# A change to a kernel

A Trainium2 kernel in raw Bass. Each change is traced through the code before it is run; then its result is given, and at the end why.

## The inputs

From the reference program:

~~~python
kernel_name = 'mk_seq_postln_d1_jaxref_r4_fa6ba5'
~~~

The reference program's inputs, by name, type and shape:

~~~text
L0_attn_x: float32 [8, 512, 512]
L0_attn_wq: float32 [512, 2048]
L0_attn_wk: float32 [512, 512]
L0_attn_wv: float32 [512, 512]
L0_attn_wo: float32 [2048, 512]
L0_ffn_gate_w: float32 [8, 512]
L0_ffn_W: float32 [512, 512]
L0_ffn_atoms: float32 [64, 4096]
L0_ffn_expert_atom_weights: float32 [8, 64]
L0_ffn_importance: float32 [8, 4096]
L0_ffn_mask_idx: int32 [4096]
~~~

## The kernel

This version passes the check below. Parts that the changes do not touch are left out, as marked.

~~~python
from contextlib import ExitStack
import concourse.bass as bass
from concourse import mybir
F32 = mybir.dt.float32
F32R = mybir.dt.float32r
BF16 = mybir.dt.bfloat16
I32 = mybir.dt.int32
U32 = mybir.dt.uint32
ALU = mybir.AluOpType
ACT = mybir.ActivationFunctionType
AX = mybir.AxisListType
P = 128
NB, T, DM = 8, 512, 512
H, HKV, HD = 16, 4, 128
G = H // HKV
C = DM // P
TT = T // P
NIT = NB * HKV
NE, NA, NS = 8, 64, 4096
NJ = NS // P
QUAD = 4
NT = NB * TT
# ... lines 23 to 25 left out
CAP = NB * T
ETILES = CAP // P
TILES = (2 * CAP + NE * (P - 1)) // P
GROUP = 4
TURNS = -(-TILES // GROUP)
JT = GROUP * TURNS
# ... lines 32 to 42 left out
class Routing:
    def __init__(self, sb, sem, psum, r_dram, x1_dram, table):
        self.psum, self.r_dram, self.x1_dram, self.table = psum, r_dram, x1_dram, table
        self.product8 = sb("route_product8", [P, 2, NE])
        self.stats = sb("route_stats", [P, 6])
# ... lines 48 to 55 left out
        self.gap = sb("route_gap", [P, 2])
        self.number = sb("route_number", [P, NE])
# ... lines 58 to 62 left out
        self.rank_i = sb("route_rank_i", [P, 2], I32)
        self.tile_i = sb("route_tile_i", [P, 2], I32)
        self.place_i = sb("route_place_i", [P, 2], I32)
# ... lines 66 to 77 stand in the diff
        self.s_var = sem("route_var")
        self.s_rstd_ready = sem("route_rstd_ready")
        self.s_x1_ready = sem("route_x1_ready")
        self.s_x1_out = sem("route_x1_out")
        self.s_gap_ready = sem("route_gap_ready")
        self.s_gap_exp = sem("route_gap_exp")
# ... lines 84 to 87 left out
        self.s_placed = sem("route_placed")
        self.s_token_copied = sem("route_token_copied")
# ... lines 90 to 93 left out
class First:
    def __init__(self, sb, sem):
# ... lines 96 to 102 left out
        self.s_w_in = [sem(f"weight_slot_{j}_loaded") for j in range(1 + G)]
# ... lines 104 to 107 left out
        self.s_xt, self.s_xt_hi, self.s_xt_lo = sem("xT_ready"), sem("xT_hi_ready"), sem("xT_lo_ready")
def build(nc, x, wq, wk, wv, wo, gate_w, w_ffn, atoms, eaw, importance, mask_idx, out):
    r_dram = nc.dram_tensor("attn_residual", (NT - TT, P, DM), F32, kind="Internal").ap()
# ... lines 111 to 117 stand in the diff
    wq_v = wq.rearrange("(c p) n -> p c n", p=P)
    wk_v = wk.rearrange("(c p) n -> p c n", p=P)
    wv_v = wv.rearrange("(c p) n -> p c n", p=P)
    wo_v = wo.rearrange("(h p) n -> p h n", p=P)
    with ExitStack() as top:
        def sem(name):
            return top.enter_context(nc.semaphore(name))
        ident = top.enter_context(nc.sbuf_tensor("ident", [P, P], F32))
# ... lines 126 to 128 left out
        psum = top.enter_context(nc.psum_tensor("psum", [P, 8, 512], F32))
# ... lines 130 to 133 left out
        s_passed = sem("waits_passed")
        def sb(name, shape, dt=F32):
            return top.enter_context(nc.sbuf_tensor(name, shape, dt))
        R = Routing(sb, sem, psum, r_dram, x1_dram, table)
        y_acc = top.enter_context(nc.sbuf_tensor("y_acc", [P, TT, DM], F32))
        with ExitStack() as early:
            def early_sb(name, shape, dt=F32):
                return early.enter_context(nc.sbuf_tensor(name, shape, dt))
            F = First(early_sb, sem)
            R.place_early(early_sb)
            expert_entries(nc, sem, psum, ident, ident_bf, causal_bf, lower, upper, ones, R, F, row_i, entry_sum, d_dram,
                           x_rows, wq_v, wk_v, wv_v, gate_w, w_ffn, atoms, eaw, importance, mask_idx)
            attention(nc, sem, s_passed, psum, ident, ident_bf, causal_bf, upper, ones, R, F, row_i, entry_sum, y_acc, x_rows,
                      r_store, d_dram, wq_v, wk_v, wo_v)
        experts(nc, sem, s_passed, psum, ident, upper, ones, R, y_acc, gate_w, d_dram, y_dram)
        combine(nc, sem, s_passed, R, y_dram, out_rows)
def route_load(sp, R, tt, row):
    wait_apart(sp, R.s_x1_out, 16 * (tt + 1), R.passed)
    wait_apart(sp, R.s_ranks_read, tt + 1, R.passed)
    sp.dma_start(R.rows[:], row).then_inc(R.s_rows_in, 16)
def route_store(sp, R, tt, row):
    wait_apart(sp, R.s_x1_ready, tt + 1, R.passed)
    sp.dma_start(row, R.rows[:]).then_inc(R.s_x1_out, 16)
def route_rstd(pool, R, tt):
    wait_apart(pool, R.s_var, tt + 1, R.passed)
# ... lines 159 to 170 stand in the diff
def route_ranks(pe, R, tt, upper, ones, bank):
    pe.wait_ge(R.s_chosen_ready, tt + 1)
    pe.wait_ge(R.s_ranks_read, tt + 1)
# ... lines 174 to 176 left out
def route_step(dve, R, tt, k, ins):
    ins.then_inc(R.s_chain, 1)
    wait_apart(dve, R.s_chain, tt * CHAIN + k, R.passed)
def route_variance(dve, R, tt):
# ... lines 181 to 183 left out
    dve.tensor_scalar(R.var_eps[:], R.mean_var[:, 1:2], EPS, None, ALU.add).then_inc(R.s_var, 1)
def route_normalize(dve, R, tt):
    dve.wait_ge(R.s_rstd_ready, tt + 1)
    dve.tensor_scalar(R.rows[:], R.rows[:], R.mean_var[:, 0:1], R.rstd[:], ALU.subtract, ALU.mult).then_inc(R.s_x1_ready, 1)
    dve.wait_ge(R.s_x1_ready, tt + 1)
def route_logits(dve, R, tt, experts):
    for e in experts:
        dve.tensor_tensor_reduce(R.product[:, e % 2], R.rows[:], R.gate[:, e], 1.0, 0.0, ALU.mult, ALU.add,
                                 R.logits[:, e:e + 1]).then_inc(R.s_chain, 1)
        if e:
            wait_apart(dve, R.s_chain, tt * CHAIN + 2 + e, R.passed)
def route_choose(dve, R, tt):
    step = lambda k, ins: route_step(dve, R, tt, k, ins)
    wait_apart(dve, R.s_chain, tt * CHAIN + 10, R.passed)
    step(11, dve.tensor_scalar(R.clipped[:], R.logits[:], 50.0, -50.0, ALU.min, ALU.max))
    step(12, dve.max(R.best[:], R.clipped[:]))
    dve.tensor_tensor(R.gap[:, 0:1], R.best[:, 1:2], R.best[:, 0:1], ALU.subtract).then_inc(R.s_gap_ready, 1)
    step(13, dve.max_index(R.best_at[:], R.best[:], R.clipped[:]))
    step(14, dve.tensor_copy(R.expert[:], R.best_at[:, 0:2]))
    for k in range(2):
        last = dve.tensor_scalar(R.chosen[:, k], R.number[:], R.expert[:, k:k + 1], None, ALU.is_equal)
    step(15, last)
    dve.tensor_tensor(R.chosen[:, 2], R.chosen[:, 0], R.chosen[:, 1], ALU.add).then_inc(R.s_chosen_ready, 1)
    dve.tensor_copy(R.experts[:, :, bass.ds(tt, 1)].rearrange("p k a -> p (k a)"), R.expert[:])
# ... lines 208 to 215 stand in the diff
    dve.tensor_copy(R.ranks[:], R.psum[:, bank, 0:NE]).then_inc(R.s_ranks_read, 1)
    wait_apart(dve, R.s_ranks_read, tt + 2, R.passed)
    step(18, dve.tensor_tensor(R.counts[:], R.counts[:], R.chosen[:, 2], ALU.add))
    for k in range(2):
        step(19 + k, dve.tensor_tensor_reduce(R.product8[:, k], R.ranks[:], R.chosen[:, k], 1.0, 0.0, ALU.mult, ALU.add,
# ... lines 221 to 227 left out
    dve.wait_ge(R.s_placed, 32 * (tt + 1))
    dve.tensor_tensor(R.place_tile[:], R.tile_f[:], R.place_i[:], ALU.add).then_inc(R.s_place_ready, 1)
# ... lines 230 to 232 left out
def split_slot(pool, F, j, k, passed):
    pool_round(pool, F.w_hi[:, j], F.w_raw[:, j]).then_inc(F.s_pool_step, 1)
    wait_apart(pool, F.s_pool_step, k + 1, passed)
    pool.tensor_tensor(F.w_lo[:, j], F.w_raw[:, j], F.w_hi[:, j].bitcast(F32), ALU.subtract).then_inc(F.s_w_split, 1)
def high_xT(act, F, psum, b, chunks):
    for c in chunks:
        act.wait_ge(F.s_xt, b * C + c + 1)
        act.copy(F.xT_hi[:, c], psum[:, (BANK_A, BANK_C)[c % 2], :]).then_inc(F.s_xt_hi, 1)
# ... lines 241 to 253 left out
def expert_entries(nc, sem, psum, ident, ident_bf, causal_bf, lower, upper, ones, R, F, row_i, entry_sum, d_dram, x_rows,
                   wq_v, wk_v, wv_v, gate_w, w_ffn, atoms, eaw, importance, mask_idx):
    with ExitStack() as ctx:
        def sb(name, shape, dt=F32):
            return ctx.enter_context(nc.sbuf_tensor(name, shape, dt))
        idx_i, idx_r_i, idx_c_i = sb("idx_i", [P, NJ], I32), sb("idx_r_i", [P, NJ], I32), sb("idx_c_i", [P, NJ], I32)
        idx_f, row_f, dup, gap_f = sb("idx_f", [P, NJ]), sb("row_f", [P, NJ]), sb("dup", [P, NJ]), sb("gap_f", [P, NJ])
# ... lines 261 to 267 stand in the diff
        atoms_sb, imp_sb = sb("atoms_sb", [NA, NS]), sb("imp_sb", [NE, NS])
        w_sb, wT = sb("w_sb", [P, TT, DM]), sb("wT", [P, C, DM])
        fill_sb = sb("fill_sb", [P, 2, DM * NE])
        s_const_step, s_const = sem("consts_step"), sem("consts_ready")
# ... lines 272 to 277 left out
        s_wT_pe, s_wT = sem("w_ffn_turned"), sem("w_ffnT_ready")
# ... lines 279 to 299 left out
        def _(pool):
            pool.dma_start(idx_i[:], mask_idx.rearrange("(p j) -> p j", p=P)).then_inc(s_idx_in, 16)
            pool.dma_start(eaw_sb[:], eaw).then_inc(s_eaw_in, 16)
            pool.dma_start(R.gate[:].rearrange("p e d -> p (e d)"),
                           gate_w.rearrange("e d -> (e d)").unsqueeze(0).broadcast_to([P, NE * DM])).then_inc(s_gate_in, 16)
            pool.memset(ident[:], 0.0).then_inc(s_const_step, 1)
# ... lines 306 to 313 left out
            pool.affine_select(out=ident[:], in_=ident[:], compare_op=ALU.not_equal, fill=1.0, base=0,
                               pattern=[[-1, P]], channel_multiplier=1).then_inc(s_const, 1)
            pool.affine_select(out=causal_bf[:], in_=causal_bf[:], compare_op=ALU.is_ge, fill=MASKED, base=0,
                               pattern=[[-1, P]], channel_multiplier=1).then_inc(s_const, 1)
            pool.affine_select(out=lower[:], in_=lower[:], compare_op=ALU.is_gt, fill=0.0, base=0,
                               pattern=[[-1, P]], channel_multiplier=1).then_inc(s_const, 1)
# ... lines 320 to 323 left out
            pool.iota(spare_i[:], pattern=[[0, 1]], base=DM * DM, channel_multiplier=1).then_inc(s_const, 1)
            pool.wait_ge(s_const, 4)
            pool.tensor_copy(ident_bf[:], ident[:]).then_inc(s_const, 1)
            pool.tensor_copy(R.number[:], number_i[:])
            halves = R.table.rearrange("(h p n) a -> h p (n a)", h=2, p=P // 2)
            for half in range(2):
                pool.dma_start(halves[half], zeros_i[0:P // 2]).then_inc(R.s_placed, 16)
            for c in range(C):
                pool.wait_ge(s_wT, c + 1)
                if c >= 2:
                    pool.wait_ge(s_fill_out[c % 2], 16)
                pool_round(pool, fill_sb[:, c % 2].rearrange("p (r e) -> p r e", e=NE),
                                 wT[:, c, :].unsqueeze(2).broadcast_to([P, DM, NE])).then_inc(s_fill, 1)
# ... lines 337 to 340 left out
            pool.wait_ge(R.s_placed, 32)
        @block.tensor
        def _(pe):
            pe.wait_ge(s_const, 5)
# ... lines 345 to 350 left out
            pe.transpose(psum[0:NA, 5, 64:64 + NE], eaw_e[:], ident[0:NE, 0:NE]).then_inc(s_mixT_pe, 1)
# ... lines 352 to 365 left out
            pe.wait_ge(s_wT, C)
# ... lines 367 to 384 left out
        def _(act):
# ... lines 386 to 388 left out
            act.activation(entry[:].rearrange("p j e -> p (j e)"), psum[:, 4, 0:NJ * NE], ACT.Exp,
                           scale=-1.0).then_inc(s_imp_e, 1)
            high_xT(act, F, psum, 0, range(C))
            act.wait_ge(F.s_wv_in, 16)
            act.copy(F.wv_hi[:], F.wo_raw[:, 0:C, :]).then_inc(F.s_wv_hi, 1)
        @block.vector
        def _(dve):
            chain = 0
            def after(ins):
                nonlocal chain
                chain += 1
                ins.then_inc(s_chain, 1)
                dve.wait_ge(s_chain, chain)
# ... lines 402 to 408 left out
            dve.tensor_scalar(idx_r_i[:], idx_i[:], SHIFT, None, ALU.logical_shift_right)
            after(dve.tensor_scalar(idx_c_i[:], idx_i[:], DM - 1, SHIFT, ALU.bitwise_and, ALU.logical_shift_left))
            dve.wait_ge(s_exp, 1)
# ... lines 412 to 420 stand in the diff
            after(dve.tensor_copy(spare_f[:], spare_i[:]))
            dve.tensor_scalar(gap_f[:], row_f[:], -1.0, spare_f[:, 0:1], ALU.mult, ALU.add).then_inc(s_gap, 1)
            flat = entry[:].rearrange("p j e -> p (j e)")
            dve.wait_ge(s_imp_e, 1)
            after(dve.tensor_scalar(flat, flat, 1.0, None, ALU.add))
            after(dve.reciprocal(flat, flat))
            low_xT(dve, F, psum, 0, range(C))
            dve.wait_ge(s_mixed, 1)
            dve.tensor_tensor(flat, psum[:, 6, 0:NJ * NE], flat, ALU.mult).then_inc(s_entry, 1)
# ... lines 430 to 432 left out
            for q in range(NJ // QUAD):
# ... lines 434 to 442 left out
                dve.tensor_tensor(same_lower[:, q % 2], same[:, q % 2], lower[:].unsqueeze(1).broadcast_to([P, QUAD, P]),
                                  ALU.mult).then_inc(s_same_lower, 1)
# ... lines 445 to 454 left out
def wait_apart(eng, semaphore, count, passed):
    eng.wait_ge(semaphore, count)
    eng.sem_inc(passed, 1)
# ... lines 458 to 470 left out
def attention(nc, sem, s_passed, psum, ident, ident_bf, causal_bf, upper, ones, R, F, row_i, entry_sum, y_acc, x_rows, r_store,
              d_dram, wq_v, wk_v, wo_v):
    with ExitStack() as ctx:
        def sb(name, shape, dt=F32):
            return ctx.enter_context(nc.sbuf_tensor(name, shape, dt))
# ... lines 476 to 490 left out
        row_now = sb("row_now", [P, 1], I32)
        entry_now = sb("entry_now", [P, NE])
        s_wo_in = [sem(f"wo_head_{h}_loaded") for h in range(G)]
# ... lines 494 to 498 left out
        s_norm = sem("probs_normalized")
# ... lines 500 to 508 left out
        s_y, s_y_acc = sem("y_tiles_ready"), sem("y_tiles_added")
# ... lines 510 to 512 left out
        def _(sp):
# ... lines 514 to 525 left out
            def iteration(b, g, it, kind, route):
                if route:
                    wait_apart(sp, s_r_out, 16 * b, s_passed)
# ... lines 529 to 542 left out
                if kind == "batch":
                    wait_apart(sp, s_y_acc, TT + (it + 1) * TT, s_passed)
                    sp.dma_start(r_store[bass.ds(b, 1)].rearrange("a p t d -> (a p) t d"), y_acc[:]).then_inc(s_r_out, 16)
                    wait_apart(sp, s_seed, b + 2, s_passed)
                    wait_apart(sp, s_xt, (b + 2) * C, s_passed)
                    sp.dma_start(x_in[:], x_rows[bass.ds(next_batch(b), 1)].rearrange("a p t d -> (a p) t d")).then_inc(s_x_in, 16)
# ... lines 549 to 553 left out
            sp.wait_ge(R.s_x1_out, 16 * (NT - TT + 1))
        @block.gpsimd
        def _(pool):
            def split_v(g, k):
                src = v_raw[:, :, bass.ds(g * HD, HD)]
                pool.tensor_copy(v_hi[:], src).then_inc(s_pool_step, 1)
                wait_apart(pool, s_pool_step, k + 1, s_passed)
                pool.tensor_tensor(v_lo[:], src, v_hi[:].bitcast(F32), ALU.subtract).then_inc(s_vg, 1)
            def split_wo(h, it, k):
                wait_apart(pool, s_wo_in[h], 16 * (it + 1), s_passed)
                pool_round(pool, wo_hi[:, h], wo_raw[:, h]).then_inc(s_pool_step, 1)
                wait_apart(pool, s_pool_step, k + 1, s_passed)
                pool.tensor_tensor(wo_lo[:, h], wo_raw[:, h], wo_hi[:, h].bitcast(F32), ALU.subtract).then_inc(s_wo, 1)
            def normalize(n, buf):
                wait_apart(pool, s_inv, n + 1, s_passed)
# ... lines 569 to 572 left out
                last.then_inc(s_norm, 1)
            def slot(it_next, j, k):
                wait_apart(pool, s_w_in[j], 16 * (it_next + 1), s_passed)
                if j == 0:
                    wait_apart(pool, s_k, it_next, s_passed)
                else:
                    wait_apart(pool, s_q, (it_next - 1) * G + j, s_passed)
# ... lines 580 to 586 left out
            STEPS = 1 + G + 1 + G
# ... lines 588 to 782 left out
        def _(act):
# ... lines 784 to 795 left out
            def pT(n, units):
                for u in units:
                    a, z = UNIT[u]
                    act.wait_ge(s_pt, 3 * n + u + 1)
                    act.copy(pT_hi[:, a:z], psum[:, BANKS_PT[u], 0:z - a]).then_inc(s_pt_hi, 1)
# ... lines 801 to 808 left out
            def kT(it):
                act.wait_ge(s_k, it + 1)
                act.copy(kT_hi[:], psum[:, BANK_A, :]).then_inc(s_k_hi, 1)
            def oT(n, h):
                act.wait_ge(s_o, n + 1)
                act.copy(oT_hi[:, h], psum[:, BANK_B, :]).then_inc(s_o_hi, 1)
            def v(b):
                for t in range(TT):
                    act.wait_ge(s_v, b * TT + t + 1)
                    act.copy(v_raw[:, t], psum[:, (BANK_C, BANK_B)[t % 2], :]).then_inc(s_v_raw, 1)
# ... lines 819 to 856 left out
        def _(dve):
# ... lines 858 to 865 left out
            def inverse(n, buf):
                dve.wait_ge(s_exp, 3 * n + 3)
                dve.reciprocal(row_inv[:, buf], row_sum[:, buf]).then_inc(s_inv, 1)
# ... lines 869 to 883 left out
            def qT(n, buf):
                dve.wait_ge(s_q_hi, n + 1)
                dve.scalar_tensor_tensor(out=qT_lo[:, buf], in0=psum[:, BANK_A, :], scalar=SCALE,
                                         in1=qT_hi[:, buf].bitcast(F32), op0=ALU.mult, op1=ALU.subtract).then_inc(s_q_lo, 1)
# ... lines 888 to 893 left out
            def add_rows(it, t):
                dve.wait_ge(s_y, it * TT + t + 1)
                dve.tensor_tensor(y_acc[:, t], psum[:, (BANK_C, BANK_B)[t % 2], :], y_acc[:, t], ALU.add).then_inc(s_y_acc, 1)
# ... lines 897 to 951 left out
def experts(nc, sem, s_passed, psum, ident, upper, ones, R, rows, gate_w, d_dram, y_dram):
    LAST = NT - TT
    with ExitStack() as ctx:
        def sb(name, shape, dt=F32):
            return ctx.enter_context(nc.sbuf_tensor(name, shape, dt))
        d_hi, d_lo = sb("d_hi", [P, C, NE, DM], F32R), sb("d_lo", [P, C, NE, DM], F32R)
        STAGES = 3
# ... lines 959 to 965 stand in the diff
        tile_expert, tile_start, tile_step = sb("tile_expert", [P, JT]), sb("tile_start", [P, JT]), sb("tile_step", [P, JT])
        tile_expert_i, tile_number_i = sb("tile_expert_i", [P, JT], I32), sb("tile_number_i", [P, JT], I32)
        behind, behind_tiles = sb("behind", [P, NE, JT]), sb("behind_tiles", [P, NE, JT])
        row, row_step = sb("row", [P, 2 * NT]), sb("row_step", [P, 2 * NT])
        gate_rows, gateT = sb("gate_rows", [NE, DM]), sb("gateT", [P, C, NE])
        x1T, logitsT = sb("x1T", [P, C, TT * P]), sb("logitsT", [NE, TT * P])
        stats, mean_var, var_eps = sb("last_stats", [P, TT, 6]), sb("last_mean_var", [P, TT, 2]), sb("last_var_eps", [P, TT])
        rstd, halves = sb("last_rstd", [P, TT]), sb("minus_halves", [P, TT])
        clipped, best = sb("last_clipped", [P, TT, NE]), sb("last_best", [P, TT, 8])
        best_at, gap, share_sum = sb("last_best_at", [P, TT, 8], U32), sb("last_gap", [P, 2, TT]), sb("last_share_sum", [P, TT])
        expert, chosen = sb("last_expert", [P, TT, 2]), sb("last_chosen", [P, 3, TT, NE])
        before = sb("chosen_before", [P, TT + 1, NE])
        ranks, rank, product8 = sb("last_ranks", [P, TT, NE]), sb("last_rank", [P, TT, 2]), sb("last_product8", [P, TT, 2, NE])
        rank_i, tile_i, place_i = sb("last_rank_i", [P, TT, 2], I32), sb("last_tile_i", [P, TT, 2], I32), sb("last_place_i", [P, TT, 2], I32)
        tile_f, place_tile = sb("last_tile_f", [P, TT, 2]), sb("last_place_tile", [P, TT, 2], I32)
        s_d_in = [sem(f"d_stage_{k}_loaded") for k in range(STAGES)]
        s_d_hi, s_d_lo, s_d_lo_pool = sem("d_hi_ready"), sem("d_lo_ready"), sem("d_lo_pool_ready")
# ... lines 983 to 989 stand in the diff
        s_y_out = [sem(f"expert_rows_{k}_stored") for k in range(GROUP)]
        s_gate_in, s_var, s_rstd, s_x1, s_x1_out = (sem("gate_rows_loaded"), sem("last_variances_ready"),
# ... lines 992 to 994 left out
        s_gap, s_gap_exp = sem("last_gaps_ready"), sem("last_gaps_exped")
        s_chosen, s_ranked, s_place, s_halves = (sem("last_chosen_ready"), sem("last_ranks_ready"),
# ... lines 997 to 1005 left out
        def _(sp):
            sp.dma_start(gate_rows[:], gate_w).then_inc(s_gate_in, 16)
            weights = d_dram[0:DM * DM, :].rearrange("(c p h r) e -> c h p (r e)", c=C, p=P, h=2)
            for q in range(PARTS):
# ... lines 1010 to 1012 left out
                sp.dma_start(stage[:, q % STAGES], weights[q // 2, q % 2]).then_inc(s_d_in[q % STAGES], 16)
                if q == 3:
# ... lines 1015 to 1021 stand in the diff
                    sp.dma_start(y_dram[bass.ds((i * GROUP + k) * P, P), :], y_rows[:, k]).then_inc(s_y_out[k], 16)
            for k in range(GROUP):
                sp.wait_ge(s_y_out[k], 16 * (TURNS + 1))
        @block.gpsimd
        def _(pool):
# ... lines 1027 to 1031 left out
            for q in range(PARTS):
# ... lines 1033 to 1036 left out
                if q == PARTS // 2 - 1:
                    pool.wait_ge(s_place, 1)
                    for t in range(TT):
# ... lines 1040 to 1046 stand in the diff
            pool.wait_ge(s_tiles, 1)
            with pool.Fori(0, TURNS) as i:
                for k in range(GROUP):
# ... lines 1050 to 1056 stand in the diff
                                            ).then_inc(s_tok_in[k], 16)
        @block.tensor
        def _(pe):
            pe.wait_ge(s_gate_in, 16)
            for c in range(C):
                last = pe.transpose(psum[:, 1, c * NE:(c + 1) * NE], gate_rows[:, c * P:(c + 1) * P], ident[0:NE, 0:NE])
            last.then_inc(s_gate, 1)
            pe.wait_ge(s_x1, TT)
# ... lines 1065 to 1077 left out
            pe.wait_ge(s_chosen, 2)
# ... lines 1079 to 1090 left out
            def multiply(j, k):
# ... lines 1092 to 1100 left out
                last.then_inc(s_y, 1)
# ... lines 1102 to 1114 left out
        def _(act):
            for q in range(PARTS):
                act.wait_ge(s_d_in[q % STAGES], 16 * (q // STAGES + 1))
                for e in range(NE):
                    act.copy(place(d_hi, q, e), part(q, e)).then_inc(s_d_hi, 1)
                if q == 0:
                    for c in range(C):
                        act.wait_ge(s_x1T_pe, c + 1)
                        act.copy(x1T[:, c], psum[:, 4 + c, :]).then_inc(s_x1T, 1)
                if q == 2:
                    act.wait_ge(s_gap, 1)
                    act.activation(gap[:, 1], gap[:, 0], ACT.Exp).then_inc(s_gap_exp, 1)
            def high(j, k):
                act.wait_ge(s_turn, GROUP + j + 1)
                act.copy(xT_hi[:, k % 2].rearrange("p c n -> p (c n)"), psum[:, 2 + k % 2, :]).then_inc(s_hi, 1)
            def turn_of_loop(i, more):
                for k in range(GROUP):
                    j = i * GROUP + k
                    if k < GROUP - 1 or more:
# ... lines 1134 to 1140 stand in the diff
            turn_of_loop(TURNS - 1, False)
        @block.vector
        def _(dve):
            steps = 0
            def after(ins):
                nonlocal steps
                steps += 1
                ins.then_inc(s_step, 1)
                dve.wait_ge(s_step, steps)
            for k in range(GROUP):
                dve.memset(row[:, k:k + 1], 0.0).then_inc(s_y_out[k], 16)
            dve.memset(row_step[:], 0.0).then_inc(s_turn, GROUP)
# ... lines 1153 to 1158 left out
            dve.tensor_scalar(var_eps[:], mean_var[:, :, 1], EPS, None, ALU.add).then_inc(s_var, 1)
            dve.wait_ge(s_rstd, 1)
            for t in range(TT):
                dve.tensor_scalar(rows[:, t], rows[:, t], mean_var[:, t, 0:1], rstd[:, t:t + 1], ALU.subtract,
                                  ALU.mult).then_inc(s_x1, 1)
            dve.wait_ge(s_x1, TT)
# ... lines 1165 to 1181 left out
            dve.tensor_tensor(gap[:, 0], best[:, :, 1], best[:, :, 0], ALU.subtract).then_inc(s_gap, 1)
# ... lines 1183 to 1186 left out
            for t in range(TT):
                for k in range(2):
                    last = dve.tensor_scalar(chosen[:, k, t], R.number[:], expert[:, t, k:k + 1], None, ALU.is_equal)
            after(last)
            after(dve.tensor_tensor(chosen[:, 2], chosen[:, 0], chosen[:, 1], ALU.add))
            after(dve.tensor_copy(before[:, 0], R.counts[:]))
            for t in range(TT):
                after(dve.tensor_tensor(before[:, t + 1], before[:, t], chosen[:, 2, t], ALU.add))
            dve.tensor_copy(share_sum[:], gap[:, 0]).then_inc(s_chosen, 2)
# ... lines 1196 to 1201 stand in the diff
                for k in range(2):
                    last = dve.tensor_tensor_reduce(product8[:, t, k], ranks[:, t], chosen[:, k, t], 1.0, 0.0, ALU.mult,
                                                    ALU.add, rank[:, t, k:k + 1])
# ... lines 1205 to 1208 left out
            after(dve.scalar_tensor_tensor(out=tile_f[:], in0=expert[:], scalar=float(ETILES), in1=tile_i[:],
                                           op0=ALU.mult, op1=ALU.add))
            dve.tensor_tensor(place_tile[:], tile_f[:], place_i[:], ALU.add).then_inc(s_place, 1)
# ... lines 1212 to 1222 stand in the diff
            after(dve.tensor_scalar(tiles_i[:], counts_i[:], P_SHIFT, None, ALU.logical_shift_right))
            after(dve.tensor_copy(tiles[:], tiles_i[:]))
            after(dve.tensor_copy(ends[:, 0:1], tiles[:, 0:1]))
            for e in range(1, NE):
                after(dve.tensor_tensor(ends[:, e:e + 1], ends[:, e - 1:e], tiles[:, e:e + 1], ALU.add))
# ... lines 1228 to 1233 left out
            dve.tensor_tensor(behind_tiles[:], behind[:], tiles[:].unsqueeze(2).broadcast_to([P, NE, JT]),
                              ALU.mult).then_inc(s_behind, 1)
            after(dve.tensor_reduce(tile_expert[:], behind[:].rearrange("p e j -> p j e"), AX.X, ALU.add))
            dve.wait_ge(s_behind, 1)
            after(dve.tensor_reduce(tile_start[:], behind_tiles[:].rearrange("p e j -> p j e"), AX.X, ALU.add))
            lows(6)
            after(dve.tensor_scalar(tile_expert[:], tile_expert[:], float(NE - 1), None, ALU.min))
            after(dve.tensor_tensor(tile_step[:], tile_at[:], tile_start[:], ALU.subtract))
            after(dve.tensor_scalar(tile_step[:], tile_step[:], float(ETILES - 1), None, ALU.min))
            after(dve.scalar_tensor_tensor(out=tile_number_i[:], in0=tile_expert[:], scalar=float(ETILES),
# ... lines 1244 to 1251 stand in the diff
                for k in range(GROUP):
                    low(i * GROUP + k, k)
            flat = R.experts[:].rearrange("p k t -> p (k t)")
            after(dve.tensor_scalar(starts[:], starts[:], float(P), None, ALU.mult))
            after(dve.tensor_copy(row[:], R.all_ranks[:].rearrange("p k t -> p (k t)")))
            for e in range(NE):
                after(dve.tensor_scalar(row_step[:], flat, float(e), starts[:, e:e + 1], ALU.is_equal, ALU.mult))
                after(dve.tensor_tensor(row[:], row[:], row_step[:], ALU.add))
            after(dve.tensor_copy(R.row_i[:], row[:]))
def combine(nc, sem, s_passed, R, y_dram, out_rows):
    BUF = 4
    PAIRS = NT // 2
    OUTER = PAIRS // BUF
# ... lines 1265 to 1304 stand in the diff
        def _(pool):
            def gather(u, k):
                wait_apart(pool, s_used, 2 * u + 2, s_passed)
                for c in range(2):
                    pool.tensor_copy(row_now[:, k, c], R.row_i[:, bass.ds(c * NT + u * 2, 2)]).then_inc(s_row_now, 1)
                wait_apart(pool, s_row_now, 2 * u + 2, s_passed)
                for t in range(2):
                    for c, y in enumerate((y0, y1)):
                        pool.indirect_dma_start(out=y[:, k, t], out_offset=None, in_=y_dram,
                                                in_offset=bass.IndirectOffsetOnAxis(ap=row_now[:, k, c, t:t + 1], axis=0)
                                                ).then_inc(s_y[k], 16)
            def rstd_of(u, k):
                wait_apart(pool, s_var, u + 1, s_passed)
                pool.tensor_tensor(rstd[:, k], var_eps[:, k], halves[:], ALU.pow).then_inc(s_rstd, 1)
            def pairs(i, more):
                for k in range(BUF):
                    if k < BUF - 3 or more:
                        gather(i * BUF + k + 3, (k + 3) % BUF)
                    rstd_of(i * BUF + k, k)
# ... lines 1324 to 1326 left out
                gather(k, k)
            with pool.Fori(0, OUTER - 1) as i:
                pairs(i, True)
# ... lines 1330 to 1396 stand in the diff
                        total(u + 1, 0, i + 1)
                    shift_of(u, k)
            with dve.Fori(0, OUTER - 1) as i:
                pairs(i, True)
            pairs(OUTER - 1, False)
# ... lines 1402 to 1422 left out
~~~

## The check

Each version is built for the chip and then run in the instruction-level simulator with its race detector on. The run must end, and the outputs must be finite and agree with the reference within bounds. A version can fail by a data race, a semaphore race, a deadlock, NaN or inf, wrong values, a read of memory that it has not written, or a refusal by the build. The simulator fills memory that was never written with NaN and refuses most reads of bytes that still belong to an earlier tile.

## Change 1, to the kernel above

~~~diff
--- before.py
+++ after.py
@@ -66,12 +66,11 @@
         self.tile_f = sb("route_tile_f", [P, 2])
         self.place_tile = sb("route_place_tile", [P, 2], I32)
         self.tokens = sb("route_tokens", [P, NT], I32)
-        self.token_now = sb("route_token_now", [P, 1], I32)
+        self.slot = sb("route_slot", [P, 2, 2], I32)
         self.share_sum = sb("route_share_sum", [P, 1])
         self.row_i = sb("route_row_i", [P, 2 * NT], I32)
         self.experts = sb("route_experts", [P, 2, NT])
         self.all_ranks = sb("route_all_ranks", [P, 2, NT])
-        self.shares = sb("route_shares", [P, 2, NT])
         self.passed = sem("route_waits_passed")
         self.s_rows_in = sem("route_rows_in")
         self.s_chain = sem("route_chain")
@@ -111,7 +110,7 @@
     d_dram = nc.dram_tensor("expert_weights", (DM * DM + P, NE), F32, kind="Internal").ap()
     x_rows = x.rearrange("b (t p) d -> b p t d", p=P)
     x1_dram = nc.dram_tensor("x1", (NT * P, DM), F32, kind="Internal").ap()
-    table = nc.dram_tensor("expert_tokens", (NE * CAP, 1), I32, kind="Internal").ap()
+    table = nc.dram_tensor("expert_slots", (NE * CAP, 2), I32, kind="Internal").ap()
     y_dram = nc.dram_tensor("expert_rows", (JT * P, DM), F32, kind="Internal").ap()
     r_store = r_dram.rearrange("(b t) p d -> b p t d", t=TT)
     out_rows = out.rearrange("b (t p) d -> (b t) p d", p=P)
@@ -159,12 +158,13 @@
     pool.tensor_tensor(R.rstd[:], R.var_eps[:], R.minus_half[:], ALU.pow).then_inc(R.s_rstd_ready, 1)
 def route_place(pool, R, tt):
     wait_apart(pool, R.s_placed, 32 * (tt + 1), R.passed)
-    pool.tensor_copy(R.token_now[:], R.tokens[:, bass.ds(tt, 1)]).then_inc(R.s_token_copied, 1)
-    wait_apart(pool, R.s_token_copied, tt + 1, R.passed)
+    for k in range(2):
+        pool.tensor_copy(R.slot[:, k, 0:1], R.tokens[:, bass.ds(tt, 1)]).then_inc(R.s_token_copied, 1)
+    wait_apart(pool, R.s_token_copied, 2 * tt + 2, R.passed)
     wait_apart(pool, R.s_place_ready, tt + 1, R.passed)
     for k in range(2):
         pool.indirect_dma_start(out=R.table, out_offset=bass.IndirectOffsetOnAxis(ap=R.place_tile[:, k:k + 1], axis=0),
-                                in_=R.token_now[:], in_offset=None).then_inc(R.s_placed, 16)
+                                in_=R.slot[:, k], in_offset=None).then_inc(R.s_placed, 16)
 def route_exp(act, R, tt):
     act.wait_ge(R.s_gap_ready, tt + 1)
     act.activation(R.gap[:, 1:2], R.gap[:, 0:1], ACT.Exp).then_inc(R.s_gap_exp, 1)
@@ -208,8 +208,9 @@
     dve.wait_ge(R.s_gap_exp, tt + 1)
     step(16, dve.tensor_scalar(R.share_sum[:], R.gap[:, 1:2], 1.0, None, ALU.add))
     step(17, dve.reciprocal(R.share_sum[:], R.share_sum[:]))
-    dve.tensor_copy(R.shares[:, 0, bass.ds(tt, 1)], R.share_sum[:])
-    dve.tensor_tensor(R.shares[:, 1, bass.ds(tt, 1)], R.share_sum[:], R.gap[:, 1:2], ALU.mult)
+    dve.wait_ge(R.s_placed, 32 * (tt + 1))
+    dve.tensor_copy(R.slot[:, 0, 1:2].bitcast(F32), R.share_sum[:])
+    dve.tensor_tensor(R.slot[:, 1, 1:2].bitcast(F32), R.share_sum[:], R.gap[:, 1:2], ALU.mult)
 def route_locate(dve, R, tt, bank):
     step = lambda k, ins: route_step(dve, R, tt, k, ins)
     dve.wait_ge(R.s_ranked, tt + 1)
@@ -261,7 +262,7 @@
         spare_i, spare_f = sb("spare_i", [P, 1], I32), sb("spare_f", [P, 1])
         entry = sb("entry", [P, NJ, NE])
         same, same_lower = sb("same", [P, 2, QUAD, P]), sb("same_lower", [P, 2, QUAD, P])
-        zeros_i = sb("zeros_i", [P, NE * ETILES], I32)
+        zeros_i = sb("zeros_i", [P, 2 * NE * ETILES], I32)
         number_i = sb("number_i", [P, NE], I32)
         small = sb("small", [NE, 4])
         eaw_sb, eaw_e, eawT = sb("eaw_sb", [NE, NA]), sb("eaw_e", [NE, NA]), sb("eawT", [NA, NE])
@@ -412,9 +413,14 @@
             after(dve.reciprocal(small[:, 2:3], small[:, 1:2]))
             dve.tensor_scalar(eaw_e[:], eaw_e[:], small[:, 2:3], None, ALU.mult).then_inc(s_mix, 1)
             after(dve.tensor_tensor(row_f[:], idx_r_i[:], idx_c_i[:], ALU.add))
+            dve.wait_ge(s_const, 1)
             for c in range(C):
                 dve.wait_ge(s_wT_pe, c + 1)
-                dve.tensor_copy(wT[:, c], psum[:, c, :]).then_inc(s_wT, 1)
+                if c:
+                    dve.tensor_copy(wT[:, c, 0:c * P], psum[:, c, 0:c * P])
+                if c < C - 1:
+                    dve.tensor_copy(wT[:, c, (c + 1) * P:], psum[:, c, (c + 1) * P:])
+                dve.tensor_tensor(wT[:, c, c * P:(c + 1) * P], psum[:, c, c * P:(c + 1) * P], ident[:], ALU.add).then_inc(s_wT, 1)
             dve.wait_ge(s_mixT_pe, 1)
             dve.tensor_copy(eawT[:], psum[0:NA, 5, 64:64 + NE]).then_inc(s_mixT, 1)
             dve.wait_ge(s_const, 4)
@@ -959,7 +965,8 @@
         stage = sb("stage", [P, STAGES, DM * NE // 2])
         token_rows, y_rows = stage[:, 0].rearrange("p (k d) -> p k d", d=DM), stage[:, 1].rearrange("p (k d) -> p k d", d=DM)
         xT_hi, xT_lo = sb("tokT_hi", [P, 2, C, P], F32R), sb("tokT_lo", [P, 2, C, P], F32R)
-        token_ids, ids_now = sb("token_ids", [P, NE * ETILES], I32), sb("ids_now", [P, GROUP], I32)
+        slots, ids_now = sb("slots", [P, NE * ETILES, 2], I32), sb("ids_now", [P, GROUP], I32)
+        share_now, last_slot = sb("share_now", [P, GROUP]), sb("last_slot", [P, TT, 2, 2], I32)
         tile_at_i, tile_at = sb("tile_at_i", [P, JT], I32), sb("tile_at", [P, JT])
         counts_i, tiles_i, tiles = sb("counts_i", [P, NE], I32), sb("tiles_i", [P, NE], I32), sb("tiles", [P, NE])
         ends, starts = sb("ends", [P, NE]), sb("starts", [P, NE])
@@ -983,7 +990,7 @@
         s_ids_in, s_tile_at, s_counts, s_tiles = (sem("token_ids_loaded"), sem("tile_numbers_ready"),
                                                   sem("expert_counts_ready"), sem("expert_tiles_ready"))
         s_step, s_behind = sem("dve_step_experts"), sem("behind_ready")
-        s_ids_now = sem("ids_copied")
+        s_ids_now, s_share_now = sem("ids_copied"), sem("shares_copied")
         s_tok_in = [sem(f"token_rows_{k}_loaded") for k in range(GROUP)]
         s_turn, s_hi, s_lo = sem("tokens_turned"), sem("tokT_hi_ready"), sem("tokT_lo_ready")
         s_y, s_y_sb = sem("expert_rows_ready"), sem("expert_rows_copied")
@@ -1015,7 +1022,7 @@
                     sp.wait_ge(s_x1, TT)
                     sp.dma_start(R.x1_dram[LAST * P:, :].rearrange("(t p) d -> p t d", p=P), rows[:]).then_inc(s_x1_out, 16)
             sp.wait_ge(R.s_placed, 32 * (NT + 1))
-            sp.dma_start(token_ids[:], R.table.rearrange("(p n) a -> p (n a)", p=P)).then_inc(s_ids_in, 16)
+            sp.dma_start(slots[:].rearrange("p n a -> p (n a)"), R.table.rearrange("(p n) a -> p (n a)", p=P)).then_inc(s_ids_in, 16)
             with sp.Fori(0, TURNS) as i:
                 for k in range(GROUP):
                     wait_apart(sp, s_y_sb, i * GROUP + k + 1, s_passed)
@@ -1040,7 +1047,7 @@
                         for k in range(2):
                             pool.indirect_dma_start(
                                 out=R.table, out_offset=bass.IndirectOffsetOnAxis(ap=place_tile[:, t, k:k + 1], axis=0),
-                                in_=R.tokens[:, LAST + t:LAST + t + 1], in_offset=None).then_inc(R.s_placed, 16)
+                                in_=last_slot[:, t, k], in_offset=None).then_inc(R.s_placed, 16)
             pool.wait_ge(s_ids_in, 16)
             pool.wait_ge(s_x1_out, 16)
             pool.wait_ge(s_d_lo, sum(DVE_E))
@@ -1050,7 +1057,7 @@
                     j = i * GROUP + k
                     number = pool.value_load(tile_number_i[0:1, bass.ds(j, 1)], min_val=0, max_val=NE * ETILES - 1)
                     wait_apart(pool, s_turn, j + 1, s_passed)
-                    pool.tensor_copy(ids_now[:, k:k + 1], token_ids[:, bass.ds(number, 1)]).then_inc(s_ids_now, 1)
+                    pool.tensor_copy(ids_now[:, k:k + 1], slots[:, bass.ds(number, 1), 0]).then_inc(s_ids_now, 1)
                     wait_apart(pool, s_ids_now, j + 1, s_passed)
                     pool.indirect_dma_start(out=token_rows[:, k], out_offset=None, in_=R.x1_dram,
                                             in_offset=bass.IndirectOffsetOnAxis(ap=ids_now[:, k:k + 1], axis=0)
@@ -1134,7 +1141,8 @@
                         high(j + 1, (k + 1) % GROUP)
                     act.wait_ge(s_y, j + 1)
                     act.wait_ge(s_y_out[k], 16 * (i + 1))
-                    act.copy(y_rows[:, k], psum[:, 4 + k, :]).then_inc(s_y_sb, 1)
+                    act.wait_ge(s_share_now, j + 1)
+                    act.activation(y_rows[:, k], psum[:, 4 + k, :], ACT.Copy, scale=share_now[:, k:k + 1]).then_inc(s_y_sb, 1)
             high(0, 0)
             with act.Fori(0, TURNS - 1) as i:
                 turn_of_loop(i, True)
@@ -1196,6 +1204,14 @@
             for k in range(2):
                 dve.tensor_copy(R.experts[:, k, LAST:NT], expert[:, :, k])
             lows(2)
+            dve.wait_ge(s_gap_exp, 1)
+            dve.wait_ge(s_chosen, 2)
+            after(dve.tensor_scalar(share_sum[:], gap[:, 1], 1.0, None, ALU.add))
+            after(dve.reciprocal(share_sum[:], share_sum[:]))
+            dve.tensor_copy(last_slot[:, :, 0, 1].bitcast(F32), share_sum[:])
+            dve.tensor_tensor(last_slot[:, :, 1, 1].bitcast(F32), share_sum[:], gap[:, 1], ALU.mult)
+            for k in range(2):
+                dve.tensor_copy(last_slot[:, :, k, 0], R.tokens[:, LAST:NT])
             dve.wait_ge(s_ranked, 1)
             after(dve.tensor_copy(ranks[:].rearrange("p t e -> p (t e)"), psum[:, 0, 0:TT * NE]))
             for t in range(TT):
@@ -1212,11 +1228,6 @@
             for k in range(2):
                 dve.tensor_copy(R.all_ranks[:, k, LAST:NT], rank[:, :, k])
             lows(3)
-            dve.wait_ge(s_gap_exp, 1)
-            after(dve.tensor_scalar(share_sum[:], gap[:, 1], 1.0, None, ALU.add))
-            after(dve.reciprocal(share_sum[:], share_sum[:]))
-            dve.tensor_copy(R.shares[:, 0, LAST:NT], share_sum[:])
-            dve.tensor_tensor(R.shares[:, 1, LAST:NT], share_sum[:], gap[:, 1], ALU.mult)
             lows(4)
             dve.wait_ge(s_counts, 1)
             after(dve.tensor_scalar(counts_i[:], psum[:, 1, 0:NE], float(P - 1), None, ALU.add))
@@ -1244,8 +1255,11 @@
                                            in1=tile_step[:], op0=ALU.mult, op1=ALU.add))
             dve.tensor_copy(tile_expert_i[:], tile_expert[:]).then_inc(s_tiles, 1)
             lows(7)
+            dve.wait_ge(s_ids_in, 16)
             def low(j, k):
+                number = dve.value_load(tile_number_i[0:1, bass.ds(j, 1)], min_val=0, max_val=NE * ETILES - 1)
                 dve.wait_ge(s_hi, j + 1)
+                dve.tensor_copy(share_now[:, k:k + 1], slots[:, bass.ds(number, 1), 1].bitcast(F32)).then_inc(s_share_now, 1)
                 dve.tensor_tensor(xT_lo[:, k % 2].rearrange("p c n -> p (c n)"), psum[:, 2 + k % 2, :],
                                   xT_hi[:, k % 2].rearrange("p c n -> p (c n)").bitcast(F32), ALU.subtract).then_inc(s_lo, 1)
             with dve.Fori(0, TURNS) as i:
@@ -1265,40 +1279,28 @@
     with ExitStack() as ctx:
         def sb(name, shape, dt=F32):
             return ctx.enter_context(nc.sbuf_tensor(name, shape, dt))
-        x1, y0, y1 = sb("c_x1", [P, BUF, 2, DM]), sb("c_y0", [P, BUF, 2, DM]), sb("c_y1", [P, BUF, 2, DM])
-        first, z, y_out = sb("c_first", [P, BUF, 2, DM]), sb("c_z", [P, BUF, 2, DM]), sb("c_out", [P, BUF, 2, DM])
-        row_now, share = sb("c_row_now", [P, BUF, 2, 2], I32), sb("c_share", [P, BUF, 2, 2])
+        y0, y1 = sb("c_y0", [P, BUF, 2, DM]), sb("c_y1", [P, BUF, 2, DM])
+        z, y_out = sb("c_z", [P, BUF, 2, DM]), sb("c_out", [P, BUF, 2, DM])
+        row_now = sb("c_row_now", [P, BUF, 2, 2], I32)
         stats, mean_var, var_eps = sb("c_stats", [P, 2, 2, 6]), sb("c_mean_var", [P, BUF, 2, 2]), sb("c_var_eps", [P, BUF, 2])
         rstd, shift = sb("c_rstd", [P, BUF, 2]), sb("c_shift", [P, BUF, 2])
         halves = sb("c_minus_half", [P, 2])
-        s_x1 = [sem(f"c_x1_{k}_loaded") for k in range(BUF)]
         s_y = [sem(f"c_rows_{k}_loaded") for k in range(BUF)]
-        s_row_now, s_used, s_share, s_first = sem("c_row_copied"), sem("c_rows_used"), sem("c_share_ready"), sem("c_first_ready")
+        s_row_now, s_used = sem("c_row_copied"), sem("c_rows_used")
         s_step, s_var, s_rstd, s_shift, s_norm = (sem("c_step"), sem("c_var_ready"), sem("c_rstd_ready"),
                                                   sem("c_shift_ready"), sem("c_normalized"))
         s_out = [sem(f"c_out_{k}_stored") for k in range(BUF)]
         s_halves = sem("c_minus_half_ready")
         block = ctx.enter_context(nc.Block())
-        x1_pairs = R.x1_dram.rearrange("(u t p) d -> u p t d", t=2, p=P)
         out_pairs = out_rows.rearrange("(u t) p d -> u p t d", t=2)
         @block.sync
         def _(sp):
-            def load(u, k):
-                wait_apart(sp, s_used, 2 * u + 2, s_passed)
-                sp.dma_start(x1[:, k], x1_pairs[bass.ds(u, 1)].rearrange("a p t d -> (a p) t d")).then_inc(s_x1[k], 16)
             def store(u, k):
-                wait_apart(sp, s_norm, 2 * u + 2, s_passed)
+                wait_apart(sp, s_norm, 2 * (BUF + u) + 2, s_passed)
                 sp.dma_start(out_pairs[bass.ds(u, 1)].rearrange("a p t d -> (a p) t d"), y_out[:, k]).then_inc(s_out[k], 16)
-            for k in range(2):
-                load(k, k)
-            def pairs(i, more):
+            with sp.Fori(0, OUTER) as i:
                 for k in range(BUF):
-                    if k < BUF - 2 or more:
-                        load(i * BUF + k + 2, (k + 2) % BUF)
                     store(i * BUF + k, k)
-            with sp.Fori(0, OUTER - 1) as i:
-                pairs(i, True)
-            pairs(OUTER - 1, False)
             for k in range(BUF):
                 sp.wait_ge(s_out[k], 16 * (OUTER + 1))
         @block.gpsimd
@@ -1330,67 +1332,44 @@
             pairs(OUTER - 1, False)
         @block.scalar
         def _(act):
-            def weigh(u, k, i):
-                act.wait_ge(s_share, u + 1)
-                act.wait_ge(s_y[k], 64 * (i + 1))
-                for t in range(2):
-                    act.activation(first[:, k, t], y0[:, k, t], ACT.Copy, scale=share[:, k, 0, t:t + 1]).then_inc(s_first, 1)
             def normalize(u, k, i):
                 act.wait_ge(s_shift, 2 * u + 2)
                 act.wait_ge(s_out[k], 16 * (i + 1))
                 for t in range(2):
                     act.activation(y_out[:, k, t], z[:, k, t], ACT.Identity, bias=shift[:, k, t:t + 1],
                                    scale=rstd[:, k, t:t + 1]).then_inc(s_norm, 1)
-            weigh(0, 0, 0)
-            weigh(1, 1, 0)
-            def pairs(i, more):
+            with act.Fori(0, OUTER) as i:
                 for k in range(BUF):
-                    if k < BUF - 2:
-                        weigh(i * BUF + k + 2, k + 2, i)
-                    elif more:
-                        weigh(i * BUF + k + 2, k + 2 - BUF, i + 1)
                     normalize(i * BUF + k, k, i)
-            with act.Fori(0, OUTER - 1) as i:
-                pairs(i, True)
-            pairs(OUTER - 1, False)
         @block.vector
         def _(dve):
-            STEPS = 6
-            def shares(u, k):
-                dve.tensor_copy(share[:, k], R.shares[:, :, bass.ds(u * 2, 2)]).then_inc(s_share, 1)
+            STEPS = 4
             def total(u, k, i):
-                dve.wait_ge(s_x1[k], 16 * (i + 1))
+                wait_apart(dve, s_y[k], 64 * (i + 1), s_passed)
+                wait_apart(dve, s_norm, 2 * u + 2, s_passed)
                 for t in range(2):
-                    dve.wait_ge(s_first, 2 * u + t + 1)
-                    dve.tensor_tensor(first[:, k, t], first[:, k, t], x1[:, k, t], ALU.add).then_inc(s_step, 1)
-                for t in range(2):
-                    wait_apart(dve, s_step, STEPS * u + 1 + t, s_passed)
-                    dve.scalar_tensor_tensor(out=z[:, k, t], in0=y1[:, k, t], scalar=share[:, k, 1, t:t + 1], in1=first[:, k, t],
-                                             op0=ALU.mult, op1=ALU.add).then_inc(s_used, 1)
+                    dve.tensor_tensor(z[:, k, t], y0[:, k, t], y1[:, k, t], ALU.add).then_inc(s_used, 1)
                 for t in range(2):
                     wait_apart(dve, s_used, 2 * (BUF + u) + t + 1, s_passed)
                     dve.bn_stats(stats[:, k % 2, t], z[:, k, t]).then_inc(s_step, 1)
                 for t in range(2):
-                    wait_apart(dve, s_step, STEPS * u + 3 + t, s_passed)
+                    wait_apart(dve, s_step, STEPS * u + 1 + t, s_passed)
                     dve.bn_aggr(mean_var[:, k, t], stats[:, k % 2, t]).then_inc(s_step, 1)
-                wait_apart(dve, s_step, STEPS * u + 6, s_passed)
+                wait_apart(dve, s_step, STEPS * u + 4, s_passed)
                 dve.tensor_scalar(var_eps[:, k], mean_var[:, k, :, 1], EPS, None, ALU.add).then_inc(s_var, 1)
             def shift_of(u, k):
                 dve.wait_ge(s_rstd, u + 1)
                 for t in range(2):
                     dve.scalar_tensor_tensor(out=shift[:, k, t:t + 1], in0=mean_var[:, k, t, 0:1], scalar=-1.0,
                                              in1=rstd[:, k, t:t + 1], op0=ALU.mult, op1=ALU.mult).then_inc(s_shift, 1)
-            dve.memset(x1[:, 0], 0.0).then_inc(s_used, 2 * BUF)
+            dve.memset(stats[:], 0.0).then_inc(s_used, 2 * BUF)
+            dve.memset(shift[:], 0.0).then_inc(s_norm, 2 * BUF)
             for k in range(BUF):
                 dve.memset(y_out[:, k, 0, 0:1], 0.0).then_inc(s_out[k], 16)
-            for k in range(2):
-                shares(k, k)
             total(0, 0, 0)
             def pairs(i, more):
                 for k in range(BUF):
                     u = i * BUF + k
-                    if k < BUF - 2 or more:
-                        shares(u + 2, (k + 2) % BUF)
                     if k < BUF - 1:
                         total(u + 1, k + 1, i)
                     elif more:
~~~

### Trace

1. The diff by hunk:
   - Routing: `token_now` becomes `slot` [P,2,2] I32, and `shares` goes.
   - `table` is (NE*CAP, 2).
   - `route_place`: two token copies and [P,2] payloads; `s_token_copied` waited at 2tt+2.
   - `route_choose`: shares go to `R.slot[:, k, 1:2]` after `s_placed`.
   - `zeros_i` is doubled.
   - `wT` gains `ident` on the diagonal blocks, banks 0..3.
   - `experts`: `slots`, `share_now`, `last_slot`, `s_share_now`; shares computed earlier; `low` loads a number and a share; ACT scales `y_rows`.
   - `combine`: x1, first and share removed; `total` is y0+y1; `s_norm` seeded by 8; STEPS 4.

2. Table layout. CAP=4096, ETILES=32, so the table has 32768 rows. `halves` gives n=256, (n a)=512 per partition on 64 partitions; `zeros_i[0:64]` is 2*8*32=512 wide. They match. `slots` [P,256,2] flattened is 512, matching "(p n) a -> p (n a)". Row p*256+n has its token at column 0 and its share at 1. The `zeros_i` memset is left out.

3. Can a slot be overwritten while a scatter reads it? Zero fill makes `s_placed` 32 and each tile adds 32. For tt=0 DVE waits 32; for tt=1, 64, meaning both scatters of tile 0 landed; for tt=27, 896. Pool's token copies follow its own wait at the same count. Both writers are behind the earlier readers.

4. Does the scatter see the shares? DVE writes them after step 17, then later issues the instruction with `s_place_ready`. VectorE is strict FIFO, and `step(18)` onward also waits between. Pool waits `s_place_ready` tt+1. Token copies: two per tile, 2tt+2 exactly. The bitcast keeps four bytes, so no conversion occurs. DVE and Pool write different words.

5. Could the new DVE wait deadlock? `route_choose(tt)` needs place(tt-1), which needs `s_place_ready` tt, given by locate(tt-1), earlier on DVE. Pool's place among its other waits is left out, so only the printed chain can be checked; it has no cycle.

6. Identity. `weights` reads d_dram index (c*P+p)*DM+n, so `wT[p,c,n]` is input c*P+p, output n. Adding `ident` at columns c*P..(c+1)*P adds exactly I. c=0 writes 128:512 and block 0; c=3 writes 0:384 and block 3; middle trips write three parts. The last op carries `s_wT`, in DVE order. One PSUM and one SBUF input, both from partition 0, are legal. Result: y = x1(D+I), and s0+s1=1, so s0*y0+s1*y1 contains x1 once. Whether the entry scatter adds or replaces at masked diagonal positions stands in left-out lines. The hi/lo split keeps the remainder of values near 1.

7. Is `ident` ready? Printed `s_const` increments are ident, causal, lower, spare: 4, agreeing with `pool.wait_ge(s_const, 4)`; ident_bf makes 5, as PE waits. Count 1 is ident. PE's transposes, behind count 5, also precede `s_wT_pe`.

8. Last-tile shares. `share_sum` had a dummy copy incrementing `s_chosen` by 2; DVE waits 2 before rewriting it. `s_gap_exp` comes from ACT after part q=2, which needs stages 0 to 2 (first-use slots) and `s_x1T_pe`, and after `s_gap`, which DVE gives earlier. None of these needs `lows(3)`, so moving the wait earlier adds no printed cycle. `last_slot[:, :, 0, 1]` is [P,4], as are `share_sum`, `gap[:,1]` and `R.tokens[:, 28:32]`. All are issued before `s_place`, which Pool awaits. Total placed: 32*(28+1)+8*16=1056=32*33, what SP waits for.

9. `low`. `tile_number_i` was written inside `after`, so the register load reads finished data. `slots` is covered by `dve.wait_ge(s_ids_in, 16)`; SP's load needs Pool's scatters at q=3, which need `s_place`, already given. No cycle.

10. Can `share_now[:, k]` be overwritten under ACT? ACT order is high(j+1), activation(j). For j=4, DVE waits `s_hi` 5, from high(4), issued in turn j=3 after activation 2, hence after activation 0. For j=71 activation 69 is done, while slot 3 was last read at 67. ACT waits `s_share_now` j+1. The share op precedes `s_lo` on DVE, so PE's `s_y` cannot wait on a missing share. ACT.Copy with a [P,1] scale is legal. Empty slots have token 0 and share 0, hence finite.

11. Combine buffers. Removed waits: `s_x1`, `s_share`, `s_first`, all for removed buffers. Gather(u) waits `s_used` 2u+2: u=3 takes the seeded 8, u=4 needs 10, both adds of u=0. So y0, y1 and `row_now` are free. z reuse: total(u) waits `s_norm` 2u+2; u=4 needs 10 = 8 + normalize(0); u=15 needs 32 = 8+24, normalize(11). This also protects `shift` and, through `s_var`, `rstd`.

12. Seeds. `stats` memset gives 8 to `s_used`; bn_stats waits at least 9. `shift` memset gives 8 to `s_norm`; total(0) waits 2, hence its completion. ACT can increment `s_norm` only after `s_shift`, from a later DVE op, so no ACT increment can replace the seed. SP stores at 2*(4+u)+2: u=0 needs 10, u=15 needs 40 = 8+32.

13. Steps: stats are 4u+1, 4u+2 and aggr waits those; aggr gives 4u+3, 4u+4 and `var_eps` waits 4u+4. `s_y[k]` gets 64 per use. On the final trip k=3 skips total. Total(u+1) needs normalize(u-3), whose shift_of is earlier on DVE. No deadlock.

14. Space: `experts` grows by about 1.1 KiB and entries by 1 KiB; routing shrinks. A total cannot be formed. Six semaphores leave and one arrives.

15. No printed line yields a fault. The riskiest new access is the DVE write of `share_now[:, k]` against ACT's earlier read, closed by `dve.wait_ge(s_hi, j + 1)`; in attention, it is the share write into `R.slot`, closed by the `s_placed` wait. Remaining doubt lies in the hidden entry scatter and Pool order. The forecast is a pass.

Verdict before the run: it passes the check (chance of passing: 80 in 100).

### Result

The version passed the check. It also gave the right result on a Trainium2 chip.

## Why change 1 passed

A near version failed with a data race:

~~~text
RaceCondition: Single-core race (core 0)
WRITE(last_share_sum) without proper synchronization with prior op WRITE(last_share_sum) which is DVE instruction #2844, but this WRITE is only synchronized with DVE instructions through #2843.
Prior Instruction I-7794 : DVE TensorCopy out=[dt.float32@last_share_sum_set:[[4, 128], [1, 4]]] in=[dt.float32@last_gap_set:[[8, 128], [1, 4]]]  update:S[last_chosen_ready]+=2
[cut]
~~~

From that version to this one:

~~~diff
--- before.py
+++ after.py
@@ -1206,4 +1206,5 @@
             lows(2)
             dve.wait_ge(s_gap_exp, 1)
+            dve.wait_ge(s_chosen, 2)
             after(dve.tensor_scalar(share_sum[:], gap[:, 1], 1.0, None, ALU.add))
             after(dve.reciprocal(share_sum[:], share_sum[:]))
@@ -1296,5 +1297,5 @@
         def _(sp):
             def store(u, k):
-                wait_apart(sp, s_norm, 2 * u + 2, s_passed)
+                wait_apart(sp, s_norm, 2 * (BUF + u) + 2, s_passed)
                 sp.dma_start(out_pairs[bass.ds(u, 1)].rearrange("a p t d -> (a p) t d"), y_out[:, k]).then_inc(s_out[k], 16)
             with sp.Fori(0, OUTER) as i:
@@ -1345,5 +1346,6 @@
             STEPS = 4
             def total(u, k, i):
-                dve.wait_ge(s_y[k], 64 * (i + 1))
+                wait_apart(dve, s_y[k], 64 * (i + 1), s_passed)
+                wait_apart(dve, s_norm, 2 * u + 2, s_passed)
                 for t in range(2):
                     dve.tensor_tensor(z[:, k, t], y0[:, k, t], y1[:, k, t], ALU.add).then_inc(s_used, 1)
@@ -1362,4 +1364,5 @@
                                              in1=rstd[:, k, t:t + 1], op0=ALU.mult, op1=ALU.mult).then_inc(s_shift, 1)
             dve.memset(stats[:], 0.0).then_inc(s_used, 2 * BUF)
+            dve.memset(shift[:], 0.0).then_inc(s_norm, 2 * BUF)
             for k in range(BUF):
                 dve.memset(y_out[:, k, 0, 0:1], 0.0).then_inc(s_out[k], 16)
~~~

The easiest break was in `experts`, where the share computation moved up. `dve.tensor_copy(share_sum[:], gap[:, 0]).then_inc(s_chosen, 2)` writes `share_sum`, and `after(dve.tensor_scalar(share_sum[:], gap[:, 1], 1.0, None, ALU.add))` now writes it again soon after.

The copy increments `s_chosen`, not `s_step`, and no `after` wait stands between it and the second write. The near version lacked `dve.wait_ge(s_chosen, 2)`. Its message names the first write, a TensorCopy updating `last_chosen_ready` by 2, as DVE instruction #2844, while the later write was synchronized only through #2843. The message does not print that later write; it is likely the `tensor_scalar`. With the wait, the copy has completed before the second write.

Before the change the same pair stood further apart. There `dve.wait_ge(s_ranked, 1)` came between them, and PE supplies the ranks behind `pe.wait_ge(s_chosen, 2)`, so that chain likely ordered the writes. The move put the second write ahead of it.

The deciding rule comes from the message: two writes of the same bytes on VectorE need a wait that covers the first, or an explicit drain, between them, and queue order does not count. Whether the near version would give wrong data on a chip is not run. The version here passed the check and was right on the chip.

The trace in hindsight. The forecast was right. Step 8 decided it: it saw that the copy increments `s_chosen` by 2 and that DVE waits for 2 before rewriting `share_sum`.

Step 11 is false where it says the removed waits were "all for removed buffers". `s_first` also ordered the reuse of `z`: ACT issued `weigh(u)` after `normalize(u-3)`, so the wait covered `normalize(u-4)`. The new `s_norm` wait takes over that work, as the same step then counts.

Step 5 rested on left-out Pool order and step 6 on the left-out entry scatter. The pass settles both for the check, and the chip result confirms the values there.

To carry over. When a computation moves up past a cross-engine wait on the same engine, check each buffer it rewrites for an earlier write that signals a different semaphore from the step counter, and find the wait that still covers that write.
